# A change to a kernel

A Trainium2 kernel in raw Bass. Each change is traced through the code before it is run; then its result is given, and at the end why.

## The inputs

From the reference program:

~~~python
kernel_name = 'mk_perceiver_d2_seqx_r8_4f14db'
~~~

The reference program's inputs, by name, type and shape:

~~~text
x: float32 [1, 128, 512]
ctx_4096: float32 [1, 2048, 512]
L0_xattn_Wq: float32 [512, 4096]
L0_xattn_Wk: float32 [512, 512]
L0_xattn_Wv: float32 [512, 512]
L0_xattn_Wo: float32 [4096, 512]
L0_attn_wq_a: float32 [128, 512]
L0_attn_q_a_ln_w: float32 [128]
L0_attn_wq_b: float32 [4096, 128]
L0_attn_wkv_a: float32 [96, 512]
L0_attn_kv_a_ln_w: float32 [32]
L0_attn_wkv_b: float32 [6144, 32]
L0_attn_wo: float32 [512, 4096]
L0_ffn_gate_w: float32 [513, 3]
L0_ffn_gate_b: float32 [3]
L0_ffn_w1: float32 [3, 512, 512]
L0_ffn_b1: float32 [3, 512]
L0_ffn_w2: float32 [3, 512, 512]
L0_ffn_b2: float32 [3, 512]
L1_xattn_Wq: float32 [512, 4096]
L1_xattn_bq: float32 [4096]
L1_xattn_Wkv: float32 [512, 2048]
L1_xattn_bkv: float32 [2048]
L1_xattn_Wo: float32 [4096, 512]
L1_xattn_bo: float32 [512]
L1_attn_in_proj_w: float32 [18560, 512]
L1_attn_conv_w: float32 [10240, 1, 4]
L1_attn_conv_b: float32 [10240]
L1_attn_dt_bias: float32 [128]
L1_attn_A_log: float32 [128]
L1_attn_D: float32 [128]
L1_attn_norm_w: float32 [8192]
L1_attn_out_proj_w: float32 [512, 8192]
L1_ffn_weight: float32 [512, 512]
L1_ffn_bias: float32 [512]
L1_ffn_gate_w: float32 [8, 512]
L1_ffn_in_channel_scale: float32 [8, 512]
L1_ffn_out_channel_scale: float32 [8, 512]
~~~

## The kernel

This version passes the check below. Parts that the changes do not touch are left out, as marked.

~~~python
import math
from contextlib import ExitStack
import concourse.bass as bass
from concourse import mybir
ALU = mybir.AluOpType
ACT = mybir.ActivationFunctionType
AX = mybir.AxisListType
F32 = mybir.dt.float32
F32R = mybir.dt.float32r
P = 128
TOK = 128
D = 512
DC = D // P
CTX = 2048
# ... lines 15 to 19 left out
C_IDENT, C_ONES, C_UPTO, C_AFTER, C_CAUSAL, C_COS, C_SIN, C_MEANS = 0, 128, 256, 384, 512, 640, 672, 704
C_WIDTH = 706
class Tally:
    def __init__(self, before=()):
        self.before, self.count = dict(before), {}
    def add(self, name, by=1):
        self.count[name] = self.count.get(name, 0) + by
    def local(self, name):
        return self.count.get(name, 0)
    def at(self, name, back=0):
        return self.before.get(name, 0) + self.count.get(name, 0) - back
# ... lines 31 to 34 left out
    def of(n):
        return Nth(n // 2, n % 2)
    @property
    def value(self):
        return self.half * 2 + self.odd
    def __add__(self, k):
        carry, odd = divmod(self.odd + k, 2)
        return Nth(self.half + carry if carry else self.half, odd)
    def __sub__(self, k):
        return self + -k
def part(start, size):
    return bass.ds(start, size)
RING = 8
GROUPS = 8
SLOTS = 17
SCORE_BANKS = 2
OUT_BANKS, MAX_BANK, WORK_BANKS = (2, 3), 4, (5, 6, 7)
DELAY = 2
POOL_TILES = 11
def attention_plan(layer, tiles, per_kv, per_pair):
    chunks, value_steps = (tiles + 3) // 4, (tiles + 1) // 2
    def keys(c):
        return [("K", c)], [("KOUT", c)]
    def values(k, g):
        return [("V", k)], [("VOUT", k, g)]
    def both(pair):
        return pair[0] + pair[1]
    def first_queries():
        return [("QA", 0), ("QB", 0), ("QC", 0), ("QCOL", 0), ("QHI", 0), ("QLO", 0)]
    def boundary(g, h, leftover):
        more, old = h + 1 < GROUPS, g >= 0
        o = [("QA", h + 1)] if more else []
# ... lines 67 to 77 stand in the diff
        plan = []
        for k in range(tiles):
            plan += [("S", 0, k), ("KEEP", 0, k), ("MAX", 0, k)] + between.get(k, [])
        return plan
    if layer == 0:
        plan = [("WK",), ("CTX", 0), ("WV",), ("K", 0), ("NORM",), ("KOUT", 0), ("CTX", 1), ("V", 0), ("XTURN",),
                ("XOUT",), ("VOUT", 0, -1), ("V", 1), ("TURNED",)]
        plan += first_queries()[:3] + [("VOUT", 1, -1), ("LATENT",), ("CTX", 2)] + first_queries()[3:]
        between = {}
        for c in range(4):
            between[4 * c - 1] = both(keys(c + 1)) + ([("CTX", 3)] if c == 0 else [])
            between[4 * c] = both(values(2 * c + 2, -1))
            if c < 3:
                between[4 * c + 1] = both(values(2 * c + 3, -1))
        plan += between[-1] + opening(between)
    else:
        plan = [("WK",), ("WV",)] + both(keys(0)) + [("XTURN",), ("XOUT",)] + both(values(0, -1)) + [("TURNED",)]
        plan += first_queries() + both(keys(1))
        fills = [values(1, -1), keys(2), values(2, -1), keys(3)] + [values(k, -1) for k in range(3, value_steps)]
        between = {k: both(fill) for k, fill in zip((0, 1, 3, 4, 6, 8, 10, 12, 14), fills)}
        between[5] = [("WK",)]
        plan += opening(between)
    plan += boundary(-1, 0, [])
    for g in range(GROUPS):
        h = g + 1
        ahead = h < GROUPS
        new_keys = ahead and h % per_kv == 0
        new_values = ahead and h % per_pair == 0
        next_values = list(range(value_steps)) if new_values else []
        for i in range(tiles + DELAY):
            k = i - DELAY
            scored = ahead and 0 <= k < tiles
            evictions = []
            if i == 8 and h + 1 < GROUPS and (h + 1) % per_pair == 0:
                plan += [("WV",)]
            if new_keys and i % 4 == 0 and i // 4 < chunks:
                fill, out = keys(i // 4)
                plan += fill
                evictions += out
            if next_values and i >= 3 and i % 2 == 1:
                fill, out = values(next_values.pop(0), g)
                plan += fill
                evictions += out
            if i == 14 and h + 1 < GROUPS and (h + 1) % per_kv == 0:
                plan += [("WK",)]
            if scored:
                plan += [("S", h, k)]
            if i < tiles:
                plan += [("EXP", g, i)]
            if scored:
# ... lines 128 to 139 stand in the diff
            plan += evictions
# ... lines 141 to 148 stand in the diff
    "LATENT": {},
    "NORM": {},
# ... lines 151 to 157 stand in the diff
    "QB": {"q_part": 1},
    "QC": {"q_part": 1},
    "QCOL": {"q_col": 1},
    "QHI": {"q_hi": 1},
    "QLO": {"q_lo": 1},
    "K": {"work": 1, "k_full": 1},
    "KOUT": {"k_hi": 1, "k_lo": 1},
    "V": {"work": 1, "v_full": 1},
    "VOUT": {"v_out": 1},
    "S": {"s_full": 1},
    "KEEP": {"s_kept": 1},
    "MAX": {"s_max": 1},
    "TURN": {"work": 1, "m_turned": 1},
    "NEG": {"m_neg": 1},
    "ROW": {"m_row": 1},
    "SUB": {"subs": 1},
    "EXP": {"exps": 1},
# ... lines 175 to 182 stand in the diff
ITEMS = {"WK": 1, "WV": 2, "QA": 4, "WO": 1}
STEPS = {
    "pe_steps": [("m_latent", 1), ("m_aT_full", 1), ("e_means", 1), ("e_logits", 1), ("e_chosen", 1),
                 ("s_dt_full", 1), ("s_cb_full", 2), ("f_logits", 1), ("f_rT_full", 1), ("f_scales", 2),
                 ("f_xT_full", 1), ("f_out_full", 1)],
    "act_steps": [("latent_hi", 1), ("m_sq", 2), ("m_aT_ready", 1), ("e_abs", 1), ("e_exp", 1), ("s_dt_abs", 1),
                  ("s_dt_exp", 1), ("s_a_exp", 1), ("s_dt_ln", 1),
                  ("f_sign_ready", 1), ("f_exp", 1), ("f_rT_ready", 1), ("f_os_ready", 1), ("f_xT_ready", 1)],
    "early_loads0": [("ctx_part1", 16), ("e_w2_in0", 16)],
    "early_loads1": [("ctx_part2", 16), ("e_w2_in1", 16)],
    "early_loads2": [("ctx_part3", 16), ("e_w2_in2", 16)],
    "dve_steps": [("latent_lo", 1), ("m_var", 1), ("m_a_ready", 1), ("m_x_sum", 1),
                  ("e_weighed", 1), ("e_ratio", 1), ("e_neg_max", 1), ("e_choice", 1), ("e_x_sum", 1),
                  ("bq_scaled", 1), ("bo_added", 1), ("s_dt_u", 1), ("s_cb_ready", 2),
                  ("f_neg_max", 1), ("f_inv", 1), ("f_routing", 1),
                  ("f_scaled", 1), ("f_biased", 1), ("f_y", 1), ("f_x_sum", 1)],
    "pool_steps": [("m_cleared", 2), ("m_spread", 6), ("m_cpad_clear", 1), ("m_cpad_ready", 4)],
}
for _k in range(8):
    STEPS[f"slot_loads{_k}"] = [(f"m_wo_in{_k}", 64 if _k < 2 else 48), (f"s_w_in{_k}", 0)]
SHARED = {}
for _carrier, _signals in STEPS.items():
    _before = 0
    for _name, _times in _signals:
        SHARED[_name] = (_carrier, _before)
        _before += _times
def build(nc, a, out):
    where = [-(-nc.sbuf_base // 64) * 64]
    def place(name, shape, dt=F32, at=None):
        size = 4
        for n in shape[1:]:
# ... lines 214 to 220 left out
    with ExitStack() as ctx:
        sems = {}
        def sem(name):
            name = SHARED.get(name, (name, 0))[0]
            if name not in sems:
                sems[name] = ctx.enter_context(nc.semaphore(name))
            return sems[name]
        def reach(name, times=1):
            return sem(name), SHARED.get(name, (name, 0))[1] + times
        banks = ctx.enter_context(nc.psum_tensor("banks", [P, 8, 512], F32))
        NORM_BANK = 7
        const = place("const", [P, C_WIDTH])
        ident = const[:, C_IDENT:C_IDENT + P]
        ones = const[:, C_ONES:C_ONES + P]
# ... lines 235 to 252 left out
        scores = place("scores", [P, SLOTS, 512])
# ... lines 254 to 258 left out
        diag = place("diag", [P, 4, P])
# ... lines 260 to 269 left out
        top = place("top", [P, 512])
        total = place("total", [P, 512])
        stat = place("stat", [P, 8])
# ... lines 273 to 353 left out
        def ln_dve(dve, n):
# ... lines 355 to 358 left out
            nc.vector.tensor_scalar(ln[:, 8:9], ln[:, 7:8], EPS, None, ALU.add).then_inc(sem("ln_var"), 1)
# ... lines 360 to 367 left out
        def rsqrt_dve(dve, v, y, t):
# ... lines 369 to 375 left out
            nc.vector.scalar_tensor_tensor(y, t, 1.5, y, ALU.add, ALU.mult).then_inc(sem("root_step"), 1)
# ... lines 377 to 382 left out
        def ln_pe_turn(pe, n):
            pe.wait_ge(*reach("xln_ready", n + 1))
            for c in range(DC):
                mm = pe.transpose(banks[:, NORM_BANK if n else MAX_BANK, c * P:(c + 1) * P], xln[:, c * P:(c + 1) * P], ident)
# ... lines 387 to 390 left out
        def three_passes(pe, dst, pairs, start=True, stop=True):
            for n, (w_hi, w_lo, m_hi, m_lo) in enumerate(pairs):
                pe.matmul(dst, w_hi, m_hi, start=start and n == 0, stop=False)
                pe.matmul(dst, w_hi, m_lo, start=False, stop=False)
                mm = pe.matmul(dst, w_lo, m_hi, start=False, stop=stop and n == len(pairs) - 1)
            return mm
        def ctx_load(sp, n):
            if n:
                sp.dma_start(scores[:, 4 * n:4 * n + 4, :], a["ctxT"][:, 512 * n:512 * (n + 1)]
                             .rearrange("(c p) n -> p c n", p=P)).then_inc(sem(f"ctx_in{n}"), 16)
                return
            for c in range(DC):
                sp.dma_start(scores[:, c, :], a["ctxT"][c * P:(c + 1) * P, 0:512]
                             ).then_inc(sem(f"ctx_part{c}" if c else "ctx_in0"), 16)
        def latent_act(act):
            act.wait_ge(*reach("xlnT_ready", 1))
            nc.scalar.activation(ctx_hi[:, :, CTX:KMAX], xlnT[:], ACT.Copy).then_inc(sem("latent_hi"), 1)
        def latent_dve(dve):
            dve.wait_ge(*reach("latent_hi", 1))
            nc.vector.tensor_tensor(ctx_lo[:, :, CTX:KMAX], xlnT[:], ctx_hi[:, :, CTX:KMAX].bitcast(F32),
                                    ALU.subtract).then_inc(sem("latent_lo"), 1)
        def ctx_act_block(act, n):
            if n:
                act.wait_ge(sem(f"ctx_in{n}"), 16)
                nc.scalar.activation(ctx_hi[:, :, 512 * n:512 * (n + 1)], scores[:, 4 * n:4 * n + 4, :], ACT.Copy
                                     ).then_inc(sem("ctx_hi"), 1)
                return
            for c in range(DC):
                act.wait_ge(*reach(f"ctx_part{c}" if c else "ctx_in0", 16))
                nc.scalar.activation(ctx_hi[:, c, 0:512], scores[:, c, :], ACT.Copy).then_inc(sem("ctx_hi"), 1)
        def ctx_dve_block(dve, n):
            if n:
                dve.wait_ge(*reach("ctx_hi", DC + n))
                k = slice(512 * n, 512 * (n + 1))
                nc.vector.tensor_tensor(ctx_lo[:, :, k], scores[:, 4 * n:4 * n + 4, :], ctx_hi[:, :, k].bitcast(F32),
                                        ALU.subtract).then_inc(sem("ctx_lo"), 1)
                return
            for c in range(DC):
                dve.wait_ge(*reach("ctx_hi", c + 1))
                nc.vector.tensor_tensor(ctx_lo[:, c, 0:512], scores[:, c, :], ctx_hi[:, c, 0:512].bitcast(F32),
                                        ALU.subtract).then_inc(sem("ctx_lo"), 1)
        def per_head(ap, n, w):
            return ap.unsqueeze(1).broadcast_to([P, n, w])
        def per_column(ap, n, w):
# ... lines 435 to 445 stand in the diff
                self.norm = (0, 3)[layer]
                self.tiles, self.per_kv, self.per_pair = ((17, 2, 4), (16, 1, 2))[layer]
                self.plan = attention_plan(layer, self.tiles, self.per_kv, self.per_pair)
                self.Wq, self.Wo = a[f"Wq{layer}"], a[f"Wo{layer}"]
                self.before = before.totals() if before else {}
                self.x_bank = {}
                items = sum(by * self.before.get(kind, 0) for kind, by in ITEMS.items())
                self.slot_before = [(items + RING - 1 - s) // RING for s in range(RING)]
            def sem(self, name):
                return sem("x_" + name)
            def item(self, t, number=0):
                n = sum(by * t.local(kind) for kind, by in ITEMS.items()) + number
                loads = n // RING + 1 + self.slot_before[n % RING]
                return ring[:, n % RING, :], (self.sem(f"ring_in{n % RING}"), 16 * loads)
            def totals(self):
                last = []
                self.walk(lambda e, t: last.append(t))
                return last[-1].count
            def walk(self, visit, early=None):
                tally = Tally(self.before)
                for n, e in enumerate(self.plan):
                    if early is None or early == (n < 2):
                        visit(e, tally)
                    for name, by in SIGNALS[e[0]].items():
                        tally.add(name, by)
                    tally.add(e[0])
            def unit(self, e):
                return e[1] * self.tiles + e[2]
            def work_bank(self, t):
                return WORK_BANKS[t.local("work") % len(WORK_BANKS)]
            def key_part(self, c):
                return c * 512, min(512, self.tiles * P - c * 512)
            def sync(self, sp):
# ... lines 479 to 481 left out
                def between(n):
                    if L == 0:
                        if n == 3:
                            sp.dma_start(const[:], a["const"]).then_inc(sem("const_in"), 16)
                        for block in {1: (0,), 3: (1,), 7: (2, 3)}.get(n, ()):
# ... lines 487 to 499 left out
                def visit(e, t):
# ... lines 501 to 509 left out
                    elif e[0] == "WO":
                        g, j = e[1:]
                        if (g, j) == (GROUPS - 1, 0):
# ... lines 513 to 523 left out
            def pe(self, pe):
                bank_read = {}
                key_done, value_done = {}, {}
                def bank_for(number, name, value):
                    if number in bank_read:
                        pe.wait_ge(*bank_read[number])
                    bank_read[number] = (self.sem(name), value)
                    return banks[:, number, :]
# ... lines 532 to 535 left out
                def visit(e, t):
# ... lines 537 to 543 left out
                    elif kind in ("QA", "QB", "QC"):
                        if kind == "QA":
                            self.q_bank = bank_for(self.work_bank(t), "q_col", t.at("q_col") + 1)
                        dst = self.q_bank
                        w = [ring_item(t, c if kind == "QA" else c - 4) for c in range(DC)]
                        for h in {"QA": (0, 1), "QB": (2,), "QC": (3,)}[kind]:
                            for c in range(DC):
                                mm = pe.matmul(dst[:, h * P:(h + 1) * P], w[c][:, h * P:(h + 1) * P], xlnT[:, c, :],
                                               start=(c == 0), stop=(c == 3))
                        mm.then_inc(self.sem("q_part"), 1)
                    elif kind == "K":
                        c = e[1]
                        out = t.at("k_full") + 1
                        dst = bank_for(self.work_bank(t), "k_lo", out)
# ... lines 558 to 566 left out
                        for d in range(DC):
                            if self.layer == 0 and d and t.local("K") == 0:
                                pe.wait_ge(*reach("ctx_lo", d + 1))
                            mm = three_passes(pe, dst[:, 0:w], [(wk_hi[:, d, :], wk_lo[:, d, :], ctx_hi[:, d, o:o + w],
                                                                 ctx_lo[:, d, o:o + w])], start=(d == 0), stop=(d == 3))
                        mm.then_inc(self.sem("k_full"), 1)
                    elif kind == "V":
                        out = t.at("v_full") + 1
                        dst = bank_for(self.work_bank(t), "v_out", out)
# ... lines 576 to 583 left out
                        for n, tile in enumerate(range(2 * e[1], min(2 * e[1] + 2, self.tiles))):
                            k = slice(tile * P, (tile + 1) * P)
                            mm = three_passes(pe, dst[:, n * 256:(n + 1) * 256],
                                              [(ctx_hi[:, d, k], ctx_lo[:, d, k], wv_hi[:, d, :], wv_lo[:, d, :])
                                               for d in range(DC)])
                        mm.then_inc(self.sem("v_full"), 1)
                    elif kind == "S":
                        tile, u = e[2], self.unit(e)
                        dst = bank_for(u % SCORE_BANKS, "s_max", t.at("s_max") + 1)
                        pe.wait_ge(self.sem("k_lo"), key_done[tile // 4])
                        if tile == 0:
                            pe.wait_ge(self.sem("q_lo"), t.at("q_lo"))
                        k = slice(tile * P, (tile + 1) * P)
                        three_passes(pe, dst, [(k_hi[:, k], k_lo[:, k], q_hi[:], q_lo[:])]
                                     ).then_inc(self.sem("s_full"), 1)
                    elif kind == "TURN":
                        dst = bank_for(self.work_bank(t), "m_neg", t.at("m_neg") + 1)
                        pe.wait_ge(self.sem("s_max"), t.at("s_max"))
                        for h in range(4):
                            mm = pe.transpose(dst[:, h * P:(h + 1) * P], top[:, h * P:(h + 1) * P], ident)
                        mm.then_inc(self.sem("m_turned"), 1)
                    elif kind == "ROW":
                        pe.wait_ge(self.sem("m_neg"), t.at("m_neg"))
                        if t.local("ROW"):
                            pe.wait_ge(self.sem("subs"), t.at("subs"))
                        for h in range(4):
                            mm = pe.transpose(banks[:, MAX_BANK, h * P:(h + 1) * P],
                                              stat[:, h:h + 1].broadcast_to([P, P]), ident)
                        mm.then_inc(self.sem("m_row"), 1)
                    elif kind == "PV":
                        g, tile = e[1:]
                        u = self.unit(e)
# ... lines 616 to 638 stand in the diff
                        pe.wait_ge(self.sem("held"), t.at("held"))
                        w = ring_item(t, 0)
                        pe.matmul(dst, heads[:, j, :], w, start=True, stop=True
                                  ).then_inc(self.sem("wo_part"), 1)
                self.walk(visit)
            def act(self, act, early=None):
                def visit(e, t):
                    kind = e[0]
                    bank = banks[:, self.work_bank(t), :]
                    if kind == "XOUT":
                        ln_act(act, self.norm)
                    elif kind == "LATENT":
                        latent_act(act)
                    elif kind == "CTX":
                        ctx_act_block(act, e[1])
                    elif kind == "WK":
                        weights, landed = self.item(t)
                        act.wait_ge(*landed)
                        if t.local("K"):
                            act.wait_ge(self.sem("k_full"), t.at("k_full"))
                        nc.scalar.activation(wk_hi[:].rearrange("p c n -> p (c n)"), weights,
                                             ACT.Copy).then_inc(self.sem("wk_hi"), 1)
                    elif kind == "WV":
                        if t.local("V"):
                            act.wait_ge(self.sem("v_full"), t.at("v_full"))
                        for h in range(2):
                            weights, landed = self.item(t, h)
                            act.wait_ge(*landed)
                            nc.scalar.activation(wv_hi[:, 2 * h:2 * h + 2, :].rearrange("p c n -> p (c n)"), weights,
                                                 ACT.Copy).then_inc(self.sem("wv_hi"), 1)
                    elif kind == "QHI":
                        act.wait_ge(self.sem("q_col"), t.at("q_col"))
# ... lines 671 to 673 left out
                    elif kind == "K":
                        self.key_bank = bank
                    elif kind == "V":
                        self.value_bank = bank
# ... lines 678 to 689 left out
                    elif kind == "VOUT":
                        k, g = e[1:]
                        n = min(2, self.tiles - 2 * k)
                        if self.layer == 0:
                            act.wait_ge(self.sem("v_full"), t.at("v_full"))
                            if g >= 0:
                                act.wait_ge(self.sem("pv"), self.before.get("pv", 0) + g * self.tiles + 2 * k + n)
                            nc.scalar.activation(values[:, 2 * k:2 * k + n, :].rearrange("p t n -> p (t n)"),
                                                 self.value_bank[:, 0:256 * n], ACT.Copy).then_inc(self.sem("v_out"), 1)
                    elif kind == "KEEP":
                        u = self.unit(e)
                        act.wait_ge(self.sem("s_full"), t.at("s_full"))
                        if u >= SLOTS:
                            act.wait_ge(self.sem("pv"), self.before.get("pv", 0) + u - SLOTS + 1)
                            act.wait_ge(self.sem("sums"), self.before.get("sums", 0) + u - SLOTS + 1)
                        nc.scalar.activation(scores[:, u % SLOTS, :], banks[:, u % SCORE_BANKS, :],
                                             ACT.Copy).then_inc(self.sem("s_kept"), 1)
                    elif kind == "EXP":
                        s = scores[:, self.unit(e) % SLOTS, :]
                        act.wait_ge(self.sem("subs"), self.before.get("subs", 0) + self.unit(e) + 1)
                        nc.scalar.activation(s, s, ACT.Exp).then_inc(self.sem("exps"), 1)
                    elif kind == "HOLD":
# ... lines 712 to 714 left out
                        nc.scalar.activation(flat(heads[:]), banks[:, OUT_BANKS[e[1] % 2], :], ACT.Copy
                                             ).then_inc(self.sem("held"), 1)
                self.walk(visit, early)
            def dve(self, dve, early=None):
                def minus(out, in0, hi):
                    return nc.vector.tensor_tensor(out, in0, hi.bitcast(F32), ALU.subtract)
                def visit(e, t):
                    kind = e[0]
                    bank = banks[:, self.work_bank(t), :]
# ... lines 724 to 744 left out
                    elif kind == "QA":
                        self.q_bank = bank
                    elif kind == "QCOL":
                        g = e[1]
                        if self.layer == 1 and g == 0:
                            dve.wait_ge(*reach("bo_in", 16))
                            nc.vector.tensor_tensor(x[:], x[:], rows[:], ALU.add).then_inc(sem("bo_added"), 1)
# ... lines 752 to 756 left out
                        else:
                            ins = nc.vector.scalar_tensor_tensor(
# ... lines 759 to 761 left out
                                ALU.mult, ALU.add)
# ... lines 763 to 766 left out
                    elif kind == "K":
                        self.key_bank = bank
                    elif kind == "V":
                        self.value_bank = bank
                    elif kind == "KOUT":
# ... lines 772 to 776 left out
                        else:
                            kv = t.local("KOUT") // 4
                            nc.vector.scalar_tensor_tensor(
                                k_lo[:, o:o + w], self.key_bank[:, 0:w], bias_k[:, kv:kv + 1],
                                k_hi[:, o:o + w].bitcast(F32), ALU.add, ALU.subtract).then_inc(self.sem("k_lo"), 1)
                    elif kind == "VOUT" and self.layer == 1:
                        k, g = e[1:]
                        n = min(2, self.tiles - 2 * k)
                        pair = t.local("VOUT") // 8
                        bias = (bias_near, bias_far)[pair // 2][:, pair % 2, :]
                        dve.wait_ge(self.sem("v_full"), t.at("v_full"))
                        if g >= 0:
                            dve.wait_ge(self.sem("pv"), self.before.get("pv", 0) + g * self.tiles + 2 * k + n)
                        nc.vector.tensor_tensor(values[:, 2 * k:2 * k + n, :],
                                                self.value_bank[:, 0:256 * n].rearrange("p (t n) -> p t n", n=256),
                                                bias.unsqueeze(1).broadcast_to([P, n, 256]), ALU.add
                                                ).then_inc(self.sem("v_out"), 1)
                    elif kind == "MAX":
                        u = self.unit(e)
                        dve.wait_ge(self.sem("s_kept"), self.before.get("s_kept", 0) + u + 1)
                        s = banks[:, u % SCORE_BANKS, :]
                        if e[2] == 0:
                            if e[1]:
                                dve.wait_ge(self.sem("m_turned"), t.at("m_turned"))
                            ins = nc.vector.tensor_copy(top[:], s)
                        else:
                            dve.wait_ge(self.sem("s_max"), t.at("s_max"))
                            ins = nc.vector.tensor_tensor(top[:], top[:], s, ALU.max)
                        ins.then_inc(self.sem("s_max"), 1)
                    elif kind == "TURN":
                        self.turn_bank = bank
                    elif kind == "NEG":
                        dve.wait_ge(self.sem("m_turned"), t.at("m_turned"))
                        if e[1]:
                            dve.wait_ge(self.sem("m_row"), t.at("m_row"))
                        nc.vector.tensor_reduce(stat[:, 0:4], self.turn_bank.rearrange("p (h n) -> p h n", h=4), AX.X,
                                                ALU.max, negate=True).then_inc(self.sem("m_neg"), 1)
                    elif kind == "SUB":
                        u = self.unit(e)
                        s = scores[:, u % SLOTS, :]
                        if e[2] == 0:
# ... lines 818 to 828 stand in the diff
                        g, j = e[1:]
                        dve.wait_ge(self.sem("wo_part"), self.before.get("wo_part", 0) + 4 * g + j + 1)
                        dve.wait_ge(self.sem("e_inv"), t.at("e_inv"))
                        if t.local("XADD"):
                            dve.wait_ge(self.sem("x_sum"), t.at("x_sum"))
                        nc.vector.scalar_tensor_tensor(x[:], self.x_bank[j], stat[:, 4 + j:5 + j], x[:], ALU.mult, ALU.add
                                                       ).then_inc(self.sem("x_sum"), 1)
                self.walk(visit, early)
                if not early:
                    dve.wait_ge(self.sem("x_sum"), self.before.get("x_sum", 0) + 4 * GROUPS)
            def pool(self, pool):
                def visit(e, t):
                    if e[0] == "SUM":
                        u = self.unit(e)
                        pool.wait_ge(self.sem("exps"), self.before.get("exps", 0) + u + 1)
# ... lines 844 to 850 stand in the diff
                            ins = nc.gpsimd.tensor_tensor(total[:], total[:], s, ALU.add)
                        ins.then_inc(self.sem("sums"), 1)
                self.walk(visit)
        cross = [Cross(0)]
        cross.append(Cross(1, cross[0]))
        MLA_SCALE = P ** -0.5 * (0.1 * math.log(128.0) + 1.0) ** 2
        QUADS = NHEAD // 4
        cos = const[:, C_COS:C_COS + 32]
        sin = const[:, C_SIN:C_SIN + 32]
        PRODUCT_BANK = (4, 6)
        attended = cross[0].totals()
        def heads_of(ap):
            return ap.rearrange("p (h n) -> p h n", h=4)
        def mla_first_loads(sp):
            sp.wait_ge(cross[0].sem("s_full"), attended["s_full"])
            sp.dma_start(flat(m_wkc[:]), a["m_wkc"]).then_inc(sem("m_wkv_in"), 16)
            sp.dma_start(flat(m_wvc[:]), a["m_wvc"]).then_inc(sem("m_wkv_in"), 16)
            sp.dma_start(m_wa[:], a["m_wa"].rearrange("(c p) n -> p c n", p=P)).then_inc(sem("m_wa_in"), 16)
            sp.dma_start(m_lnw[:, 0:1], a["m_lnq"]).then_inc(sem("m_wa_in"), 16)
            for j in range(4):
                sp.dma_start(m_lnw[32 * j:32 * j + 32, 1:2], a["m_lnkv"]).then_inc(sem("m_wa_in"), 16)
        def mla_second_loads(sp):
            sp.wait_ge(cross[0].sem("pv"), attended["pv"] - cross[0].tiles + 8)
            sp.wait_ge(cross[0].sem("sums"), attended["sums"] - POOL_TILES + 8)
            sp.dma_start(flat(m_wqn[:]), a["m_wqn"]).then_inc(sem("m_wq_in"), 16)
            sp.dma_start(m_wqpe[:], a["m_wqpe"]).then_inc(sem("m_wq_in"), 16)
        def mla_sync(sp):
            sp.wait_ge(cross[0].sem("pv"), attended["pv"])
            for h in range(NHEAD):
                if h >= WO_SLOTS:
                    sp.wait_ge(*reach("m_wo_used", h - WO_SLOTS + 1))
                sp.dma_start(m_wo[:, h % WO_SLOTS, :], a["m_wo"][h * P:(h + 1) * P, :]
# ... lines 883 to 890 left out
        def mla_pe(pe):
# ... lines 892 to 916 left out
            def queries(n):
# ... lines 918 to 921 left out
                for h in range(4):
                    mm = pe.transpose(banks[0:96, 3, h * P:(h + 1) * P], m_q[:, n % 2, h, :], ident)
                mm.then_inc(sem("m_qT_full"), 1)
            def scores(n):
# ... lines 926 to 932 left out
            def turn_probs(n):
# ... lines 934 to 936 left out
                for h in range(4):
                    mm = pe.transpose(banks[:, 5, h * P:(h + 1) * P], m_p[:, n % 3, h, :], ident)
# ... lines 939 to 959 left out
            for c in range(DC):
                mm = pe.transpose(banks[:, NORM_BANK, c * P:(c + 1) * P], xln[:, c * P:(c + 1) * P], ident)
# ... lines 962 to 971 left out
            pe.transpose(banks[:, 1, 0:P], m_a[:, 0:P], ident)
            pe.transpose(banks[0:96, 1, P:2 * P], m_a[:, P:224], ident).then_inc(sem("m_aT_full"), 1)
# ... lines 974 to 976 left out
            for n in range(QUADS + 2):
# ... lines 978 to 985 left out
                if n < QUADS:
                    scores(n)
# ... lines 988 to 1051 left out
        def rotate(dve, even, odd, first, second, heads, count):
# ... lines 1053 to 1057 left out
            nc.vector.tensor_tensor(first, t[0], t[1], ALU.subtract)
            return nc.vector.tensor_tensor(second, t[2], t[3], ALU.add)
        def mla_dve(dve):
            dve.wait_ge(*reach("m_sq", 2))
            nc.vector.tensor_scalar(ln[:, 14:15], ln[:, 12:13], 1.0 / 128, RMS_EPS, ALU.mult, ALU.add)
            nc.vector.tensor_scalar(ln[:, 15:16], ln[:, 13:14], 1.0 / 32, RMS_EPS, ALU.mult,
                                    ALU.add).then_inc(sem("m_var"), 1)
# ... lines 1065 to 1079 left out
            for n in range(QUADS + 1):
                if n:
                    h = 4 * (n - 1)
                    dve.wait_ge(*reach("m_exps", 4 * n))
                    nc.vector.reciprocal(m_st[:, 2, h:h + 4], m_st[:, 1, h:h + 4]).then_inc(sem("m_inv"), 1)
# ... lines 1085 to 1090 left out
                if n < QUADS:
# ... lines 1092 to 1094 left out
                    nc.vector.scalar_tensor_tensor(
                        m_p[:, n % 3], heads_of(banks[:, 7, :]), MLA_SCALE,
                        per_head(const[:, C_CAUSAL:C_CAUSAL + P], 4, P), ALU.mult, ALU.add).then_inc(sem("m_masked"), 1)
                    dve.wait_ge(*reach("m_masked", n + 1))
                    nc.vector.tensor_reduce(m_st[:, 0, 4 * n:4 * n + 4], m_p[:, n % 3], AX.X, ALU.max,
                                            negate=True).then_inc(sem("m_neg_max"), 1)
            dve.wait_ge(*reach("m_out_part", QUADS))
            nc.vector.tensor_tensor(x[:], x[:], banks[:, 1, :], ALU.add).then_inc(sem("m_x_sum"), 1)
            dve.wait_ge(*reach("m_x_sum", 1))
        def mla_pool_weights(pool):
            pool.wait_ge(cross[0].sem("s_full"), attended["s_full"])
            nc.gpsimd.memset(flat(m_wkbd[:]), 0.0).then_inc(sem("m_cleared"), 1)
            nc.gpsimd.memset(flat(m_wvpad[:]), 0.0).then_inc(sem("m_cleared"), 1)
# ... lines 1108 to 1117 left out
            nc.gpsimd.memset(flat(m_cpad[:]), 0.0).then_inc(sem("m_cpad_clear"), 1)
# ... lines 1119 to 1142 left out
        def moe_pe(pe):
            for e in range(3):
# ... lines 1145 to 1150 left out
                if e == 0:
                    pe.wait_ge(*reach("e_weighed", 1))
                    pe.matmul(banks[:, 0, 0:2], ones, e_s[:, 2:4], start=True, stop=True).then_inc(sem("e_means"), 1)
# ... lines 1154 to 1156 left out
            pe.matmul(banks[:, 1, 0:3], ones[0:1, :], e_row[0:1, 4:7], start=False, stop=False)
            pe.wait_ge(*reach("e_ratio", 1))
            pe.matmul(banks[:, 1, 0:3], ratio_row, e_row[0:1, 0:3], start=False, stop=True).then_inc(sem("e_logits"), 1)
            for e in range(3):
                pe.wait_ge(*reach("e_hidden", 4 * (e + 1)))
                pe.wait_ge(*reach(f"e_w2_in{e}", 16))
                bank = (6, 7, 3)[e]
                for f in range(DC):
                    pe.matmul(banks[:, bank, :], e_act[:, e, f, :], e_w2[:, e, f, :], start=(f == 0), stop=False)
                if e == 0:
                    pe.wait_ge(*reach("e_b2_in", 16))
                pe.matmul(banks[:, bank, :], ones[0:1, :], e_b2[0:1, e * D:(e + 1) * D],
                          start=False, stop=True).then_inc(sem("e_out"), 1)
                if e == 0:
                    pe.wait_ge(*reach("e_choice", 1))
                    pe.matmul(banks[:, 2, 0:6], ones[0:1, :], e_s[0:1, 40:46], start=True,
# ... lines 1173 to 1192 left out
        def moe_dve(dve):
# ... lines 1194 to 1203 left out
            then(nc.vector.tensor_scalar(e_s[:, 4:5], banks[:, 0, 1:2], 1e-8, None, ALU.add))
            then(nc.vector.reciprocal(e_s[:, 4:5], e_s[:, 4:5]))
            then(nc.vector.tensor_tensor(e_s[:, 4:5], e_s[:, 4:5], banks[:, 0, 0:1], ALU.mult))
            nc.vector.tensor_scalar(ratio_row, ones[0:1, :], e_s[0:1, 4:5], None, ALU.mult).then_inc(sem("e_ratio"), 1)
            cross[1].dve(dve, early=True)
            dve.wait_ge(*reach("e_logits", 1))
            nc.vector.tensor_reduce(e_s[:, 5:6], banks[:, 1, 0:3], AX.X, ALU.max, negate=True
                                    ).then_inc(sem("e_neg_max"), 1)
            dve.wait_ge(*reach("e_exp", 1))
            then(nc.vector.reciprocal(e_s[:, 7:8], e_s[:, 6:7]))
# ... lines 1214 to 1218 left out
            then(nc.vector.tensor_tensor(e_s[:, 28:31], e_s[:, 20:25:2], e_s[:, 21:26:2], ALU.add))
# ... lines 1220 to 1226 left out
            then(tt(34, 32, 33, ALU.add))
            then(nc.vector.tensor_scalar(e_s[:, 34:35], e_s[:, 34:35], 1e-8, None, ALU.add))
            then(nc.vector.reciprocal(e_s[:, 35:36], e_s[:, 34:35]))
# ... lines 1230 to 1232 left out
            then(nc.vector.scalar_tensor_tensor(e_s[:, 52:55], banks[:, 2, 3:6], e_s[:, 37:38], e_s[:, 48:51],
                                                ALU.mult, ALU.add))
            for e in range(3):
                dve.wait_ge(*reach("e_out", e + 1))
                ins = nc.vector.scalar_tensor_tensor(x[:], banks[:, (6, 7, 3)[e], :], e_s[:, 52 + e:53 + e], x[:],
                                                     ALU.mult, ALU.add)
# ... lines 1239 to 1265 left out
        def ssm_sync(sp):
            sp.wait_ge(cross[1].sem("x_sum"), 8 * GROUPS)
# ... lines 1268 to 1299 left out
        def ssm_pe(pe):
# ... lines 1301 to 1309 left out
            pe.matmul(banks[:, 0, 0:P], ones[0:1, :], s_row[0:1, 0:P], start=False, stop=True)
            pe.matmul(banks[:, 0, P:3 * P], ones[0:1, :], s_row[0:1, P:3 * P], start=True,
# ... lines 1312 to 1321 left out
            def heads_turned(b):
# ... lines 1323 to 1328 left out
                for t in range(4):
                    mm = pe.transpose(banks[:, 5, t * P:(t + 1) * P], s_chan[:, b % 2, t, :], ident)
# ... lines 1331 to 1355 left out
            def turn_out(b):
# ... lines 1357 to 1359 left out
                for t in range(4):
                    mm = pe.transpose(banks[:, 1 + b % 2, t * P:(t + 1) * P], s_g[:, b % 2, t * P:(t + 1) * P], ident)
# ... lines 1362 to 1376 left out
            pe.transpose(banks[:, 2, 0:P], s_acumT[:], ident).then_inc(sem("s_acum_full"), 1)
# ... lines 1378 to 1540 left out
        def ssm_dve(dve):
# ... lines 1542 to 1547 left out
            nc.vector.tensor_scalar(d[:, 5, :], d[:, 4, :], 1.0, None, ALU.add).then_inc(sem("s_dt_u"), 1)
            dve.wait_ge(*reach("s_dt_u", 1))
            then(nc.vector.tensor_scalar(d[:, 7, :], d[:, 5, :], -1.0, None, ALU.add))
            then(nc.vector.tensor_scalar(d[:, 2, :], d[:, 7, :], 0.0, None, ALU.is_equal))
            then(nc.vector.tensor_tensor(d[:, 7, :], d[:, 7, :], d[:, 2, :], ALU.add))
            then(nc.vector.reciprocal(d[:, 7, :], d[:, 7, :]))
            dve.wait_ge(*reach("s_dt_ln", 1))
            then(nc.vector.tensor_tensor(d[:, 7, :], d[:, 7, :], d[:, 6, :], ALU.mult))
            then(nc.vector.tensor_tensor(d[:, 7, :], d[:, 7, :], d[:, 2, :], ALU.add))
            then(nc.vector.tensor_tensor(d[:, 7, :], d[:, 7, :], d[:, 4, :], ALU.mult))
            then(nc.vector.scalar_tensor_tensor(d[:, 0, :], banks[:, 0, 0:P], 0.0, d[:, 7, :], ALU.max, ALU.add))
# ... lines 1559 to 1564 left out
            def taps(m):
                for k in range(1, 4):
# ... lines 1567 to 1570 left out
                    for t in range(4):
                        n = conv_tile(m) + t
                        ins = nc.vector.scalar_tensor_tensor(
                            s_conv[:, m % 2, t, k:P], banks[:, 3 + m % 2, t * P:(t + 1) * P - k],
                            s_cw[:, n, 3 - k:4 - k], s_conv[:, m % 2, t, k:P], ALU.mult, ALU.add)
                    ins.then_inc(sem("s_tap" if k < 3 else "s_conv_done"), 1)
            def silu(m, dst=None):
                dve.wait_ge(*reach("s_conv_tanh", m + 1))
                if dst is None:
                    dst = s_chan[:, m % 2]
                    if m >= 6:
                        dve.wait_ge(*reach("s_hs_full", m - 5))
                nc.vector.scalar_tensor_tensor(dst.rearrange("p t n -> p (t n)"),
                                               s_tanh[:, m % 2].rearrange("p t n -> p (t n)"), 1.0,
                                               s_conv[:, m % 2].rearrange("p t n -> p (t n)"), ALU.add,
# ... lines 1586 to 1600 left out
            def finish(b):
                dve.wait_ge(*reach("s_skip", b + 1))
                dve.wait_ge(*reach("s_y_full", b + 1))
                nc.vector.tensor_tensor(s_y[:, b % 2, :], s_y[:, b % 2, :], banks[:, 7, :], ALU.add
# ... lines 1605 to 1611 left out
            def gate(b):
                dve.wait_ge(*reach("s_gate_tanh", b + 1))
                nc.vector.scalar_tensor_tensor(s_gate[:, b % 2, :], s_gate[:, b % 2, :], 1.0, banks[:, 6, :],
                                               ALU.add, ALU.mult).then_inc(sem("s_gate_ready"), 1)
            def mean_squares(n):
                dve.wait_ge(*reach("s_squares", 2 * n + 2))
                v = s_var[:, 1, n:n + 1]
                then(nc.vector.tensor_tensor(v, s_squares[:, 2 * n:2 * n + 1], s_squares[:, 2 * n + 1:2 * n + 2],
                                             ALU.add))
                nc.vector.tensor_scalar(v, v, 1.0 / 1024, EPS, ALU.mult, ALU.add).then_inc(sem("s_var_ready"), 1)
            def accumulate(n):
# ... lines 1623 to 1626 left out
                nc.vector.scalar_tensor_tensor(x[:], banks[:, 0, :], s_var[:, 2, n:n + 1], x[:], ALU.mult, ALU.add
# ... lines 1628 to 1667 left out
        def ffn_pe(pe):
# ... lines 1669 to 1673 left out
            pe.transpose(banks[0:8, 1, 0:P], f_r[:, 8:16], ident).then_inc(sem("f_rT_full"), 1)
# ... lines 1675 to 1680 left out
            for c in range(DC):
                mm = pe.transpose(banks[:, 4, c * P:(c + 1) * P], f_xs[:, c * P:(c + 1) * P], ident)
# ... lines 1683 to 1699 left out
        def ffn_dve(dve):
            dve.wait_ge(*reach("f_logits", 1))
            nc.vector.tensor_reduce(f_r[:, 16:17], banks[:, 0, 0:8], AX.X, ALU.max, negate=True
                                    ).then_inc(sem("f_neg_max"), 1)
            dve.wait_ge(*reach("f_exp", 1))
            nc.vector.reciprocal(f_r[:, 18:19], f_r[:, 17:18]).then_inc(sem("f_inv"), 1)
# ... lines 1706 to 1711 left out
            nc.vector.tensor_tensor(x[:], x[:], f_bias[:], ALU.add).then_inc(sem("f_biased"), 1)
# ... lines 1713 to 1717 left out
            nc.vector.tensor_tensor(x[:], x[:], f_os[:], ALU.add).then_inc(sem("f_x_sum"), 1)
        block = ctx.enter_context(nc.Block())
        @block.sync
        def _(sp):
# ... lines 1722 to 1727 left out
            for n, rows_of in enumerate((bias_near, bias_far)):
                sp.dma_start(rows_of[:], a["bv1"][:, 2 * n:2 * n + 2, :].broadcast_to([P, 2, 256])
# ... lines 1730 to 1832 left out
def _constants(np):
# ... lines 1834 to 1845 left out
    return np.concatenate([
        (k == m), np.ones((128, 128)), (k <= m), (k > m), np.where(m <= k, 0.0, MASKED),
# ... lines 1848 to 1850 left out
~~~

## The check

Each version is built for the chip and then run in the instruction-level simulator with its race detector on. The run must end, and the outputs must be finite and agree with the reference within bounds. A version can fail by a data race, a semaphore race, a deadlock, NaN or inf, wrong values, a read of memory that it has not written, or a refusal by the build. The simulator fills memory that was never written with NaN and refuses most reads of bytes that still belong to an earlier tile.

## Change 1, to the kernel above

~~~diff
--- before.py
+++ after.py
@@ -67,11 +67,10 @@
         o += ([("HOLD", g)] if old else []) + leftover
         o += [("TURN", h), ("NEG", h)]
         o += [("QB", h + 1), ("QC", h + 1), ("QCOL", h + 1)] if more else []
-        o += [("COLS", g), ("INV", g)] if old else []
         o += [("ROW", h)]
         o += [("QHI", h + 1)] if more else []
         o += [("SUB", h, 0)]
-        o += [("WO", g, 0), ("WO", g, 1)] if old else []
+        o += [("SUMT", g), ("WO", g, 0), ("WO", g, 1)] if old else []
         o += [("QLO", h + 1)] if more else []
         return o
     def opening(between):
@@ -128,12 +127,15 @@
                 plan += [("KEEP", h, k)]
             if i + 1 < tiles:
                 plan += [("SUB", g, i + 1)]
+            if i == 0 and g:
+                plan += [("INV", g - 1)]
+            if i == tiles - 2 and not ahead:
+                plan += [("REST", g)]
             if scored:
                 plan += [("MAX", h, k)]
             if 1 <= i <= tiles:
                 plan += [("SUM", g, i - 1)] if ahead or i <= POOL_TILES else []
                 plan += [("PV", g, i - 1)]
-                plan += [] if ahead or i <= POOL_TILES else [("COL", g, i - 1)]
             if g and 1 <= i <= 4:
                 plan += [("WO", g - 1, i - 1)] if i > 2 else []
                 plan += [("XADD", g - 1, i - 1)]
@@ -141,8 +143,8 @@
         if ahead:
             plan += boundary(g, h, [e for k in next_values for e in both(values(k, g))])
         else:
-            plan += [("HOLD", g), ("COLS", g), ("INV", g)]
-            plan += [e for j in range(4) for e in (("WO", g, j), ("XADD", g, j))]
+            plan += [("HOLD", g), ("ALL", g), ("WO", g, 0), ("SUMT", g), ("INV", g), ("XADD", g, 0)]
+            plan += [e for j in range(1, 4) for e in (("WO", g, j), ("XADD", g, j))]
     return plan
 SIGNALS = {
     "CTX": {},
@@ -151,7 +153,8 @@
     "XTURN": {},
     "XOUT": {},
     "TURNED": {},
-    "COL": {},
+    "REST": {"e_sum": 2},
+    "ALL": {"e_sum": 2},
     "WK": {"wk_hi": 1, "wk_lo": 1},
     "WV": {"wv_hi": 2, "wv_lo": 2},
     "QA": {"work": 1, "q_part": 1},
@@ -175,8 +178,8 @@
     "SUM": {"sums": 1},
     "PV": {"pv": 1},
     "HOLD": {"held": 1},
-    "COLS": {"e_cols": 1},
-    "INV": {"e_inv": 1},
+    "SUMT": {"work": 1, "e_turned": 1},
+    "INV": {"e_sum": 1, "e_inv": 1},
     "WO": {"work": 1, "wo_part": 1},
     "XADD": {"x_sum": 1},
 }
@@ -435,11 +438,6 @@
             return ap.unsqueeze(2).broadcast_to([P, n, w])
         def flat(ap):
             return ap.rearrange("p h n -> p (h n)")
-        def column_sums(pe, g, rows_of, start, stop):
-            for h in range(4):
-                mm = pe.matmul(banks[:, OUT_BANKS[(g + 1) % 2], h:h + 1], rows_of[:, h * P:(h + 1) * P], ones[:, 0:1],
-                               start=start and h == 0, stop=stop and h == 3)
-            return mm
         class Cross:
             def __init__(self, layer, before=None):
                 self.layer = layer
@@ -616,23 +614,23 @@
                         pe.wait_ge(self.sem("exps"), self.before.get("exps", 0) + u + 1)
                         if g % self.per_pair == 0 and tile % 2 == 0:
                             pe.wait_ge(self.sem("v_out"), value_done[tile // 2])
-                        if tile == 0 and g:
-                            pe.wait_ge(self.sem("e_inv"), t.at("e_inv"))
+                        if tile == 0 and g > 1:
+                            pe.wait_ge(self.sem("held"), self.before.get("held", 0) + g - 1)
                         kv = g // self.per_kv % 2
                         pe.matmul(banks[:, OUT_BANKS[g % 2], :], values[:, tile, kv * P:(kv + 1) * P],
                                   scores[:, u % SLOTS, :], start=(tile == 0), stop=(tile == self.tiles - 1)
                                   ).then_inc(self.sem("pv"), 1)
-                    elif kind == "COL":
-                        g, tile = e[1:]
-                        if tile == POOL_TILES:
-                            pe.wait_ge(self.sem("held"), t.at("held"))
-                        column_sums(pe, g, scores[:, self.unit(e) % SLOTS, :], tile == POOL_TILES, False)
-                    elif kind == "COLS":
+                    elif kind == "SUMT":
                         g = e[1]
-                        pe.wait_ge(self.sem("sums"), t.at("sums"))
-                        if g:
-                            pe.wait_ge(self.sem("held"), t.at("held", 1))
-                        column_sums(pe, g, total, g < GROUPS - 1, True).then_inc(self.sem("e_cols"), 1)
+                        dst = bank_for(self.work_bank(t), "e_sum", t.at("e_sum") + 1)
+                        if g < GROUPS - 1:
+                            pe.wait_ge(self.sem("sums"), t.at("sums"))
+                        else:
+                            pe.wait_ge(self.sem("e_sum"), t.at("e_sum"))
+                        for h in range(4):
+                            mm = pe.transpose(dst[:, h * P:(h + 1) * P],
+                                              (total if g < GROUPS - 1 else top)[:, h * P:(h + 1) * P], ident)
+                        mm.then_inc(self.sem("e_turned"), 1)
                     elif kind == "WO":
                         j = e[2]
                         dst = bank_for(self.work_bank(t), "x_sum", self.before.get("x_sum", 0) + 4 * e[1] + j + 1)
@@ -818,11 +816,32 @@
                             dve.wait_ge(self.sem("m_row"), t.at("m_row"))
                         dve.wait_ge(self.sem("s_kept"), self.before.get("s_kept", 0) + u + 1)
                         nc.vector.tensor_tensor(s, s, banks[:, MAX_BANK, :], ALU.add).then_inc(self.sem("subs"), 1)
+                    elif kind == "SUMT":
+                        self.sum_bank = bank
+                    elif kind == "REST":
+                        first = self.unit((0, e[1], POOL_TILES)) % SLOTS
+                        last = self.unit((0, e[1], self.tiles - 3)) % SLOTS
+                        dve.wait_ge(self.sem("exps"), self.before.get("exps", 0) + GROUPS * self.tiles - 2)
+                        nc.vector.tensor_reduce(flat(diag[:]),
+                                                scores[:, first:last + 1, :].rearrange("p t n -> p n t"), AX.X, ALU.add
+                                                ).then_inc(self.sem("e_sum"), 1)
+                        dve.wait_ge(self.sem("e_sum"), t.at("e_sum") + 1)
+                        dve.wait_ge(self.sem("sums"), t.at("sums"))
+                        nc.vector.tensor_tensor(flat(diag[:]), flat(diag[:]), total[:], ALU.add
+                                                ).then_inc(self.sem("e_sum"), 1)
+                    elif kind == "ALL":
+                        first = self.unit((0, e[1], self.tiles - 2)) % SLOTS
+                        dve.wait_ge(self.sem("exps"), self.before.get("exps", 0) + GROUPS * self.tiles)
+                        nc.vector.tensor_reduce(top[:], scores[:, first:first + 2, :].rearrange("p t n -> p n t"),
+                                                AX.X, ALU.add).then_inc(self.sem("e_sum"), 1)
+                        dve.wait_ge(self.sem("e_sum"), t.at("e_sum") + 1)
+                        nc.vector.tensor_tensor(top[:], top[:], flat(diag[:]), ALU.add).then_inc(self.sem("e_sum"), 1)
                     elif kind == "INV":
-                        g = e[1]
-                        dve.wait_ge(self.sem("e_cols"), t.at("e_cols"))
-                        nc.vector.reciprocal(stat[:, 4:8], banks[:, OUT_BANKS[(g + 1) % 2], 0:4]
-                                             ).then_inc(self.sem("e_inv"), 1)
+                        dve.wait_ge(self.sem("e_turned"), t.at("e_turned"))
+                        nc.vector.tensor_reduce(stat[:, 4:8], self.sum_bank.rearrange("p (h n) -> p h n", h=4), AX.X,
+                                                ALU.add).then_inc(self.sem("e_sum"), 1)
+                        dve.wait_ge(self.sem("e_sum"), t.at("e_sum") + 1)
+                        nc.vector.reciprocal(stat[:, 4:8], stat[:, 4:8]).then_inc(self.sem("e_inv"), 1)
                     elif kind == "WO":
                         self.x_bank[e[2]] = bank
                     elif kind == "XADD":
@@ -844,7 +863,7 @@
                         s = scores[:, u % SLOTS, :]
                         if e[2] == 0:
                             if e[1]:
-                                pool.wait_ge(self.sem("e_cols"), t.at("e_cols"))
+                                pool.wait_ge(self.sem("e_turned"), t.at("e_turned"))
                             ins = nc.gpsimd.tensor_copy(total[:], s)
                         else:
                             pool.wait_ge(self.sem("sums"), t.at("sums"))
~~~

### Trace

1. Hunks in order.
- `boundary`: COLS and INV leave, and `("SUMT", g)` goes before WO(g,0).
- Group loop: INV(g-1) at i==0; REST at i==tiles-2 of the last group; COL leaves.
- Tail: HOLD, ALL, WO0, SUMT, INV, XADD0, then WO/XADD 1 to 3.
- SIGNALS: REST and ALL give e_sum 2 each, SUMT gives work and e_turned, INV gives e_sum and e_inv; `column_sums` leaves.
- PE: PV waits on held instead of e_inv; SUMT transposes `total` or `top` into a work bank.
- DVE: REST writes `diag`, ALL writes `top`, INV reduces a PSUM bank into `stat[:, 4:8]`.
- Pool: the first SUM of a group waits on e_turned.

2. Do the e_sum values agree? INV(0) to INV(6) give 7. At SUMT(g), g<7, `t.at("e_sum")` is g, so the bank release value is g+1. INV(g)'s reduce, the only reader of that bank, raises exactly that, and the reciprocal waits for `t.at("e_sum") + 1` = g+1. In the last group REST starts at 7, its add waits for 8, and it ends at 9. ALL starts at 9, its add waits for 10 and ends at 11. SUMT(7) waits for 11 and records 12; INV raises 12 and waits for 12. Layer 1 adds the layer 0 total, 12. All increments are on DVE, and each awaited count needs every earlier one. ALL's wait for 10 therefore also covers REST's second write to `diag`.

3. Does e_turned work out? SUMT(g) makes g+1. At SUM(g,0), g>=1, SUMT(g-1) is behind in the plan, so Pool waits for g before the copy over `total`. INV(g-1) waits for the same g. Every reader of `total` outside Pool in groups 0 to 6 is a SUMT, so that overwrite is held.

4. PV without e_inv: bank `OUT_BANKS[g % 2]` was last read by HOLD(g-2), which makes held equal g-1. The wait is `held ... + g - 1` for g>1: g=2 waits 1, g=7 waits 6. Group 1 has no wait. In layer 0 bank 3 is first used by group 1 as far as printed. In layer 1 its last printed reader is the third expert's sum into x, and the exponentials that PV awaits derive from that x. Column sums no longer enter these banks, so HOLD on the other bank meets no PE write there.

5. Work bank rotation at a boundary. Without leftovers: QA b0, TURN b1, SUMT b2, WO0 b0, WO1 b1. WO0 waits q_col, whose QCOL precedes on DVE; WO1 waits m_neg, given by NEG before ROW. At i==0 a K fill may take b2, so PE waits for INV(g-1), which stands later in the plan. Is that a cycle? DVE before INV has QLO, SUB(g,0) and SUB(g,1), needing q_hi, m_row and older s_kept values, all from work before K. INV needs e_turned from SUMT, which PE issued before K. SUMT needs sums for group g, whose exponentials are behind it. KOUT is appended after INV, so DVE does not wait for K first. No cycle closes.

6. A middle trip, g=4 in layer 0, with K at 0 and V at 3. V takes b0 and waits for XADD(3,0), on DVE at i=1. WO(3,2) at i=3 takes b1 and waits XADD(3,1) at i=2. K at 4 takes b2 and waits for KOUT of the first K. Each awaited DVE event is earlier in the plan. `self.sum_bank` is a Python view taken at SUMT and used before any overwrite passes the guard.

7. Tail rotation: WO0 b, SUMT b+1, WO1 b+2, WO2 b, WO3 b+1. WO2 waits x_sum 4*7+1, from XADD(7,0), which needs e_inv 8 from INV(7), which needs SUMT, issued before WO1. WO3 waits e_sum 12, raised by INV. It finishes.

8. Slots. Layer 0: unit 7*17+11 = 130, slot 11; last tile 14 is unit 133, slot 14; ALL reads slots 15 and 16. Layer 1: 112+11 = 123, slot 4; tile 13 is slot 6; ALL reads 7 and 8. Neither range wraps. Pool sums tiles 0 to 10, so all 17 or 16 tiles are counted once. REST waits for exps through tile tiles-3, ALL for all of them. REST's sums wait is full, since the last SUM is at i=11 and REST is at i=15 or 14.

9. Values. `total` has keys on partitions and (h, query) on columns. The transpose gives queries on partitions, and the reduce over n yields [P,4], the layout XADD reads as `stat[:, 4 + j:5 + j]`. ALL leaves top = last two + diag, with diag = rest + total: complete. The transposes use fp32 into a full 2 KiB bank, and DVE may read PSUM; the reductions are along the free dimension with fp32 output. No operand is illegal.

10. `top` reuse: its last readers are TURN(7)'s transposes, and NEG(7) made DVE wait for m_turned before ALL. After SUMT(7) reads it, INV(7) waits e_turned, so layer 1's first MAX copy is behind. `stat[:, 4:8]` is both read by XADD and rewritten by INV on DVE alone, and between XADD(g-2,3) and INV(g-1) DVE waits for a later increment of its own (s_max, or e_sum in the last group). ROW reads only columns 0:4.

11. Does a DMA overwrite slots that DVE now reads late? `mla_second_loads` waits for 8 PVs and 8 sums of the last group, which frees slots 0 to 7; REST begins at slot 11. `mla_sync` waits for every pv only. REST and ALL may still run at that point. If `m_wo` lay over slots 11 to 16 this would race. The placement is left out. The wait names pv without the final sums, which fits `values`, which only PV reads, and slots 8 to 10 would need Pool's last sums. Slot 16 was likewise read by the old COL after the last PV. The printed evidence points away from an overlap but does not close it.

12. `diag` is written before it is read. Other users of it, or an overlay, are in omitted lines. Semaphores: e_cols leaves, e_sum and e_turned arrive, net one more of the 256 the Trainium skill gives in its architecture overview. The total cannot be formed from the printed lines, though the shared carriers suggest thrift. Unseen lines using e_cols cannot be judged; no printed one remains.

13. Weighing: all counts, banks and slots agree, with no cycle found. The riskiest new access is DVE's late read of score slots 11 to 16 beside the MLA loads; for the second loads, whose waits free slots 0 to 7, and for `m_wo` it is closed only by inference. The remaining risks are that placement, `diag` and the semaphore total. The forecast is that the version should pass.

Verdict before the run: it passes the check (chance of passing: 79 in 100).

### Result

The version passed the check. It also gave the right result on a Trainium2 chip.

## Why change 1 passed

A near version deadlocked:

~~~text
DeadlockException: Deadlock detected!
simulate(): machine quiescent with 9 timeline(s) still parked — deadlock:
  Core 0: PE waits for DVE, DVE waits for ACT, ACT waits for PE.
  Core 0: PE is stuck at I-2279 (EventSemaphore, just before kernel.py:396): x_e_sum (Sem194) is 0 and must be >= 1. DVE I-11079 (TensorReduce, kernel.py:839) would add 1, but comes 2 instructions after I-11075, where DVE is stuck; 21 more instructions would add to it.
  Core 0: DVE is stuck at I-11075 (TensorTensor, kernel.py:718): x_k_hi (Sem231) is 5 and must be >= 6. ACT I-8320 (Activation, kernel.py:682) would add 1, but comes 1 instruction after I-8319, where ACT is stuck; 46 more instructions would add to it.
[cut]
~~~

From that version to this one (the hunks that bear on the fault; 2 others are left out):

~~~diff
--- before.py
+++ after.py
@@ -128,5 +128,5 @@
             if i + 1 < tiles:
                 plan += [("SUB", g, i + 1)]
-            if i == 1 and g:
+            if i == 0 and g:
                 plan += [("INV", g - 1)]
             if i == tiles - 2 and not ahead:
~~~

The tight spot is the work-bank rotation in layer 0, group 1. The preceding boundary takes QA b0, TURN b1, SUMT(0) b2, WO(0,0) b0 and WO(0,1) b1. K of chunk 0, which fills at `i == 0` because h = 2 divides by `per_kv`, therefore gets SUMT's bank b2. `bank_for` makes PE wait for e_sum 1, which only INV(0)'s reduce raises.

KOUT for that K sits in `evictions`, appended at the end of i = 0. With `if i == 0 and g:` INV(0) precedes that KOUT on DVE. It needs only e_turned 1, from transposes PE issued before K, so the bank is released.

The near version had `i == 1`, which puts KOUT ahead of INV(0). Its message fits: PE wants x_e_sum 1 and has 0. DVE is stuck at I-11075 on x_k_hi 6 with 5, layer 0's first five chunks being done. The TensorReduce I-11079 that would release PE comes behind it. ACT waits for PE, likely on k_full of the same K. The rule comes from the code and the message: the reader that frees a bank must come, on its in-order queue, before anything that needs the bank's next fill.

The trace in hindsight. The forecast was right. Step 5 decided it: K takes SUMT's bank, and "KOUT is appended after INV, so DVE does not wait for K first". That is exactly the order the near version broke. The same step names the wrong group in "SUMT needs sums for group g": the transposes that INV(g-1) awaits are SUMT(g-1)'s, which need the sums of group g-1, and it is those exponentials that stand earlier in the plan. Step 6 is false in "g=4 in layer 0, with K at 0 and V at 3": h = 5 divides by neither 2 nor 4, so group 4 fills neither. The group with both is g=3 (h = 4), and its rotation gives the same banks. Step 11 left the placement of `m_wo` open and inferred from the wait. Step 12 left overlays of `diag` and the semaphore total to unseen lines. The pass settles that the build has room and that the checker found no race there.

To carry over. When the read that frees a rotating PSUM bank is moved to a later plan step, find which fill takes that bank next and check that the read precedes that fill's eviction on the reading engine's queue.
